# GNN layer: all main-loop source indices held in SBUF, with the GpSimd gather loop unrolled against explicit group places

A Trainium2 kernel in raw Bass, reviewed for correctness before it was run.

## The reference

~~~python
import numpy as np
import jax
import jax.numpy as jnp
def _softmax(x, axis=-1):
    return jax.nn.softmax(x, axis=axis)
def _gelu(x):
    return jax.nn.gelu(x, approximate=True)
def _silu(x):
    return jax.nn.silu(x)
def _sigmoid(x):
    return jax.nn.sigmoid(x)
def _layernorm(x, axis=-1, eps=1e-05):
    m = jnp.mean(x, axis=axis, keepdims=True)
    v = jnp.var(x, axis=axis, keepdims=True)
    return (x - m) / jnp.sqrt(v + eps)
def _scatter_add(tgt, idx, src, axis=0):
    return tgt.at[idx].add(src)
def _segment_sum(src, seg, n):
    return jax.ops.segment_sum(src, seg, n)
kernel_name = 'mk_gnn_preln_d1_gnn_r8_1ac952'
def setup_inputs(seed: int=0):
    np.random.seed(seed)
    _w = jnp.asarray
    def _rec_inputs():
        import jax
        import jax.numpy as jnp
        _gk = jax.random.key(seed)
        x = -8.776e-05 + 1 * jax.random.normal(jax.random.fold_in(_gk, 1), (6250, 128), jnp.float32)
        _s = jax.random.randint(jax.random.fold_in(_gk, 2), (100000,), 0, 6250, jnp.int32)
        _d = jax.random.randint(jax.random.fold_in(_gk, 3), (100000,), 0, 6250, jnp.int32)
        _loop = jnp.arange(6250, dtype=jnp.int32)
        src = jnp.concatenate([_s, _d, _loop])
        dst = jnp.concatenate([_d, _s, _loop])
        _o = jnp.argsort(dst, stable=True)
        src = src[_o]
        dst = dst[_o]
        edge_attr_50 = jax.random.uniform(jax.random.fold_in(_gk, 11), (206250, 50), jnp.float32, 0.0, 1)
        return (x, src, dst, edge_attr_50)
    x, src, dst, edge_attr_50 = _rec_inputs()
    def _L0_gnn_setup():
        import jax, jax.numpy as jnp
        import numpy as np
        N_NODES = 5000
        N_EDGES = 80000
        HIDDEN = 128
        FILTERS = 128
        NG = 50
        def _mlp_params(key, d_in, d_mid, d_out):
            k1, k2 = jax.random.split(key)
            s1 = 1.0 / np.sqrt(d_in)
            s2 = 1.0 / np.sqrt(d_mid)
            return (jax.random.uniform(k1, (d_in, d_mid), jnp.float32, -s1, s1), jnp.zeros((d_mid,), jnp.float32), jax.random.uniform(k2, (d_mid, d_out), jnp.float32, -s2, s2), jnp.zeros((d_out,), jnp.float32))
        key = jax.random.key(seed)
        ks = jax.random.split(key, 6)
        h = jax.random.normal(ks[0], (N_NODES, HIDDEN), jnp.float32)
        edge_index = jax.random.randint(ks[1], (2, N_EDGES), 0, N_NODES, jnp.int64)
        dist_feat = jax.random.uniform(ks[2], (N_EDGES, NG), jnp.float32)
        fw1, fb1, fw2, fb2 = _mlp_params(ks[3], NG, FILTERS, FILTERS)
        aw1, ab1, aw2, ab2 = _mlp_params(ks[4], HIDDEN, FILTERS, FILTERS)
        ow1, ob1, ow2, ob2 = _mlp_params(ks[5], FILTERS, HIDDEN, HIDDEN)
        return {'h': h, 'edge_index': edge_index, 'dist_feat': dist_feat, 'fw1': fw1, 'fb1': fb1, 'fw2': fw2, 'fb2': fb2, 'aw1': aw1, 'ab1': ab1, 'aw2': aw2, 'ab2': ab2, 'ow1': ow1, 'ob1': ob1, 'ow2': ow2, 'ob2': ob2}
    _L0_gnn_all = _L0_gnn_setup()
    _L0_gnn_in = {k: v for k, v in _L0_gnn_all.items() if k in ('fw1', 'fb1', 'fw2', 'fb2', 'aw1', 'ab1', 'aw2', 'ab2', 'ow1', 'ob1', 'ow2', 'ob2')}
    del _L0_gnn_all
    return {'x': x, 'src': src, 'dst': dst, 'edge_attr_50': edge_attr_50, 'L0_gnn_fw1': _L0_gnn_in['fw1'], 'L0_gnn_fb1': _L0_gnn_in['fb1'], 'L0_gnn_fw2': _L0_gnn_in['fw2'], 'L0_gnn_fb2': _L0_gnn_in['fb2'], 'L0_gnn_aw1': _L0_gnn_in['aw1'], 'L0_gnn_ab1': _L0_gnn_in['ab1'], 'L0_gnn_aw2': _L0_gnn_in['aw2'], 'L0_gnn_ab2': _L0_gnn_in['ab2'], 'L0_gnn_ow1': _L0_gnn_in['ow1'], 'L0_gnn_ob1': _L0_gnn_in['ob1'], 'L0_gnn_ow2': _L0_gnn_in['ow2'], 'L0_gnn_ob2': _L0_gnn_in['ob2']}
def reference(x, src, dst, edge_attr_50, L0_gnn_fw1, L0_gnn_fb1, L0_gnn_fw2, L0_gnn_fb2, L0_gnn_aw1, L0_gnn_ab1, L0_gnn_aw2, L0_gnn_ab2, L0_gnn_ow1, L0_gnn_ob1, L0_gnn_ow2, L0_gnn_ob2):
    import jax
    import jax.numpy as jnp
    def _L0_gnn_ref(h, edge_index, dist_feat, fw1, fb1, fw2, fb2, aw1, ab1, aw2, ab2, ow1, ob1, ow2, ob2):
        import jax, jax.numpy as jnp
        import numpy as np
        N_NODES = 5000
        N_EDGES = 80000
        HIDDEN = 128
        FILTERS = 128
        NG = 50
        def _mlp_params(key, d_in, d_mid, d_out):
            k1, k2 = jax.random.split(key)
            s1 = 1.0 / np.sqrt(d_in)
            s2 = 1.0 / np.sqrt(d_mid)
            return (jax.random.uniform(k1, (d_in, d_mid), jnp.float32, -s1, s1), jnp.zeros((d_mid,), jnp.float32), jax.random.uniform(k2, (d_mid, d_out), jnp.float32, -s2, s2), jnp.zeros((d_out,), jnp.float32))
        silu = jax.nn.silu
        src, dst = (edge_index[0], edge_index[1])
        W = silu(dist_feat @ fw1 + fb1) @ fw2 + fb2
        x = silu(h @ aw1 + ab1) @ aw2 + ab2
        msg = W * x[src]
        agg = jax.ops.segment_sum(msg, dst, num_segments=h.shape[0])
        out = silu(agg @ ow1 + ob1) @ ow2 + ob2
        return h + out
    edge_index = jnp.stack([src, dst])
    h = jnp.maximum(_layernorm(x, axis=-1), 0.0)
    x = x + _L0_gnn_ref(h, edge_index, edge_attr_50, L0_gnn_fw1, L0_gnn_fb1, L0_gnn_fw2, L0_gnn_fb2, L0_gnn_aw1, L0_gnn_ab1, L0_gnn_aw2, L0_gnn_ab2, L0_gnn_ow1, L0_gnn_ob1, L0_gnn_ow2, L0_gnn_ob2)
    return x
_drawn_inputs = setup_inputs
def setup_inputs(seed=0):
    import zlib
    import numpy as np
    out = dict(_drawn_inputs(seed))
    spreads = {'L0_gnn_fb1': (0.0, 0.605),
     'L0_gnn_fb2': (0.0, 0.1),
     'L0_gnn_ab1': (0.0, 0.63),
     'L0_gnn_ab2': (0.0, 0.1),
     'L0_gnn_ob1': (0.0, 0.413),
     'L0_gnn_ob2': (0.0, 0.1)}
    factors = {'edge_attr_50': 8.0}
    for name, (base, spread) in spreads.items():
        noise = np.random.default_rng([zlib.crc32(name.encode()), seed]).standard_normal(out[name].shape)
        drawn = base * np.exp(spread * noise) if base else spread * noise
        out[name] = jnp.asarray(drawn.astype(out[name].dtype))
    for name, factor in factors.items():
        out[name] = (out[name] * factor).astype(out[name].dtype)
    return out
~~~

## The kernel before

This version passed the check below.

~~~python
import numpy as np
import concourse.bass as bass
from concourse import mybir
from contextlib import ExitStack
P = 128
F = 128
NG = 50
N_NODES = 6250
N_EDGES = 206250
NODE_TILES = -(-N_NODES // P)
CH = 7
N_CHUNKS = NODE_TILES // CH
CHC = CH * P
STAT_PARTS = ((0, 3), (3, N_CHUNKS))
TPG = 4
GC = TPG * P
EDGE_TILES = -(-N_EDGES // GC) * TPG
GROUPS = EDGE_TILES // TPG
SLOTS = 13
TT = SLOTS * TPG
TURNS = GROUPS // SLOTS - 1
EARLY = TURNS * TT
SLOTS_A = 7
PARTS = ((0, SLOTS_A), (SLOTS_A, SLOTS))
WIN = 64
RW = 512
R_WINDOWS = -(-(N_NODES + 1) // RW)
AGG = max(R_WINDOWS * RW, N_NODES + WIN)
EPS = 1e-5
assert NODE_TILES == N_CHUNKS * CH and GROUPS == (TURNS + 1) * SLOTS
LEGS, LEG_TURNS, LEG_EARLY = N_CHUNKS - 2, 5, 2
LEG_GROUPS = LEG_TURNS * SLOTS + LEG_EARLY
REST_TURNS = SLOTS - 1 - LEGS * LEG_EARLY
LAST_TURNS = TURNS - LEGS * LEG_TURNS - REST_TURNS
LAST_OUT = 4
REST_OUT = NODE_TILES - LEGS * CH - LAST_TURNS * LAST_OUT
assert REST_TURNS > 0 and LAST_TURNS > 0 and 0 < REST_OUT <= CH
OUTPUTS = LEGS + 1 + LAST_TURNS
CHECKPOINTS = [((c + 1) * LEG_TURNS * TT, (c + 1) * CHC) for c in range(LEGS)] + \
    [((TURNS - LAST_TURNS + t) * TT, (LEGS * CH + REST_OUT + t * LAST_OUT) * P) for t in range(LAST_TURNS)]
def main_part(eng, turn, early, output):
    early(0, 0, 1, 0, N_CHUNKS)
    with eng.Fori(0, LEGS) as leg:
        with eng.Fori(0, LEG_TURNS) as t:
            turn(leg * LEG_GROUPS + (t * SLOTS + 1), leg * LEG_TURNS + t)
        mlp = leg * (LEG_EARLY + 1) + (N_CHUNKS + 1)
        early(leg * LEG_GROUPS + (LEG_TURNS * SLOTS + 1), leg * LEG_EARLY + 1, LEG_EARLY, leg + 1, mlp)
        output(leg * LEG_GROUPS + (LEG_GROUPS + 1), leg * CH, CH, leg, mlp + LEG_EARLY)
    at, mlp = LEGS * LEG_GROUPS + 1, N_CHUNKS + 1 + LEGS * (LEG_EARLY + 1)
    with eng.Fori(0, REST_TURNS) as t:
        turn(t * (SLOTS + 1) + at, t + LEGS * LEG_TURNS)
        early(t * (SLOTS + 1) + (at + SLOTS), t + (LEGS * LEG_EARLY + 1), 1, t + (LEGS + 1), t + mlp)
    at += REST_TURNS * (SLOTS + 1)
    mlp += REST_TURNS
    output(at, LEGS * CH, REST_OUT, LEGS, mlp)
    with eng.Fori(0, LAST_TURNS) as t:
        turn(t * SLOTS + at, t + (TURNS - LAST_TURNS))
        output(t * SLOTS + (at + SLOTS), t * LAST_OUT + (LEGS * CH + REST_OUT), LAST_OUT, t + (LEGS + 1),
               t + (mlp + 1))
RING3 = [s % 2 for s in range(SLOTS - 1)] + [2]
RING2 = [s % 2 for s in range(SLOTS)]
def back(ring, s):
    return next(d for d in range(1, SLOTS + 1) if ring[(s - d) % SLOTS] == ring[s])
def done(place, s=0, d=0):
    return place + (SLOTS + 1 + s - d)
def run(c, d=0):
    return c + (3 - d)
def gnn_layer(nc, x, src_t, dst_t, attr_t, fw1, fb1, fw2, fb2, aw1, ab1, aw2, ab2, ow1, ob1, ow2, ob2, out):
    f32, i32, bf16 = mybir.dt.float32, mybir.dt.int32, mybir.dt.bfloat16
    ALU, ACT, AX = mybir.AluOpType, mybir.ActivationFunctionType, mybir.AxisListType
    table = nc.dram_tensor("node_table", [NODE_TILES * P, F], f32).ap()
    x_tiles = x.rearrange("(t p) f -> p t f", p=P)
    out_tiles = out.rearrange("(t p) f -> p t f", p=P)
    table_tiles = table.rearrange("(t p) f -> p t f", p=P)
    with ExitStack() as ctx:
        def sb(name, shape, dt=f32):
            return ctx.enter_context(nc.sbuf_tensor(name, shape, dt))
        def sem(name):
            return ctx.enter_context(nc.semaphore(name))
        ident = sb("ident", [P, P])
        ones = sb("ones", [P, P])
        ones_b = sb("ones_b", [P, P], bf16)
        iota = sb("iota", [P, RW])
        w = {n: sb(n, [a.shape[0], F]) for n, a in
             (("fw1_s", fw1), ("fw2_s", fw2), ("aw1_s", aw1), ("aw2_s", aw2), ("ow1_s", ow1), ("ow2_s", ow2))}
        cols = sb("cols", [P, 3])
        rows = sb("rows", [P, 3, F])
        fb2_part = sb("fb2_part", [P, 3, F], bf16)
        fb2_rest = sb("fb2_rest", [P, 2, F])
        fb2_rows = sb("fb2_rows", [P, TPG, F], bf16)
        xs = sb("xs", [P, NODE_TILES, F])
        hs = sb("hs", [P, 2, CH, F])
        hT = sb("hT", [P, CHC])
        mid = sb("mid", [P, CHC])
        res = sb("res", [P, CH, F])
        stats = sb("stats", [P, TT, 6])
        moments = sb("moments", [P, 4, NODE_TILES])
        dst_i = sb("dst_i", [P, EDGE_TILES], i32)
        first_dst = sb("first_dst", [1, GROUPS])
        rel = sb("rel", [P, EDGE_TILES])
        cover = sb("cover", [P, EDGE_TILES], bf16)
        in_order = sb("in_order", [P, EDGE_TILES], bf16)
        n_well = sb("n_well", [P, 1])
        n_left = sb("n_left", [P, 1], i32)
        agg = sb("agg", [P, AGG])
        src_ab = [sb("src_a", [P, SLOTS_A * TPG], i32), sb("src_b", [P, (SLOTS - SLOTS_A) * TPG], i32)]
        attr = sb("attr", [NG, SLOTS * GC])
        xg = sb("xg", [P, SLOTS, GC])
        hid = sb("hid", [P, 3, GC])
        msg = sb("msg", [P, 3, GC])
        onehot = sb("onehot", [P, 3, TPG, WIN])
        e_src = sb("e_src", [P, TT], i32)
        e_x = sb("e_x", [P, TT, F])
        e_moments = sb("e_moments", [P, 4, TT])
        e_attr = sb("e_attr", [NG, LEG_EARLY, GC])
        e_row = sb("e_row", [P, GC])
        warm = sb("warm", [P, 1])
        r_src = src_ab[0][:, 0:1]
        r_onehot = msg[:, 1, :]
        r_dst = xg[:, 1:5, :].rearrange("p s c -> p (s c)")[:, 0:EDGE_TILES]
        banks = [ctx.enter_context(nc.psum_tensor(f"banks{i}", [P, 1024], f32)) for i in range(4)]
        bank = [banks[i // 2][:, 512 * (i % 2):512 * (i % 2) + 512] for i in range(8)]
        hid_ps, fil_ps, sum_ps = bank[0:3], bank[3:6], bank[6:8]
        l1_ps, tr_ps, l2_ps, misc_ps = banks
        left_ps = sum_ps[1][:, 0:1]
        e_l1_ps, e_tr_ps, e_l2_ps = bank[0], bank[3], bank[4]
        s_node_wts, s_wts, s_cols, s_rows, s_dst = (sem(n) for n in ("s_node_wts", "s_wts", "s_cols", "s_rows", "s_dst"))
        s_x = [sem(f"s_x{i}") for i in range(N_CHUNKS)]
        s_pool, s_set, s_base, s_rel, s_cover, s_left = (
            sem(n) for n in ("s_pool", "s_set", "s_base", "s_rel", "s_cover", "s_left"))
        s_fb2, s_step, s_var, s_std, s_rstd = (sem(n) for n in ("s_fb2", "s_step", "s_var", "s_std", "s_rstd"))
        s_h, s_hx, s_tr, s_hT, s_l1, s_mid, s_l2, s_res = (
            sem(n) for n in ("s_h", "s_hx", "s_tr", "s_hT", "s_l1", "s_mid", "s_l2", "s_res"))
        s_tab, s_out, s_xs = sem("s_tab"), sem("s_out"), sem("s_xs")
        attr_in, src_in = [sem("attr_in_a"), sem("attr_in_b")], [sem("src_in_a"), sem("src_in_b")]
        gathered = [sem(f"gathered{s}") for s in range(SLOTS)]
        slot_taken, hid_sum, hid_done, fil_done, msg_done, win_done, win_added = (
            sem(n) for n in ("slot_taken", "hid_sum", "hid_done", "fil_done", "msg_done", "win_done", "win_added"))
        e_src_in = sem("e_src_in")
        e_attr_in = [sem(f"e_attr_in{r}") for r in range(LEG_EARLY)]
        r_key, r_in, r_gat, r_l1, r_hid, r_fil, r_msg, r_one, r_win, r_add = (
            sem(n) for n in ("r_key", "r_in", "r_gat", "r_l1", "r_hid", "r_fil", "r_msg", "r_one", "r_win", "r_add"))
        a_l1, a_mid, a_l2, a_res, a_out = (sem(n) for n in ("a_l1", "a_mid", "a_l2", "a_res", "a_out"))
        def edges_left(eng):
            eng.wait_ge(s_left, 1)
            return eng.value_load(n_left[0:1, 0:1], min_val=0, max_val=EDGE_TILES * P)
        block = ctx.enter_context(nc.Block())
        @block.sync
        def _(sp):
            sp.dma_start(e_src[:, :], src_t[TURNS, :, :]).then_inc(e_src_in, 16)
            for c in range(N_CHUNKS):
                sp.dma_start(xs[:, c * CH:(c + 1) * CH, :], x_tiles[:, c * CH:(c + 1) * CH, :]).then_inc(s_x[c], 16)
            sp.dma_start(dst_i[:, :], dst_t).then_inc(s_dst, 16)
            for name, a in (("fw1_s", fw1), ("fw2_s", fw2), ("ow1_s", ow1), ("ow2_s", ow2)):
                sp.dma_start(w[name][:, :], a).then_inc(s_wts, 16)
            sp.sem_inc(s_tab, 32)
            with sp.Fori(0, N_CHUNKS) as c:
                sp.wait_ge(s_res, run(c))
                sp.dma_start(table_tiles[:, bass.ds(c * CH, CH), :], res[:, :, :]).then_inc(s_tab, 16)
            def turn(place, n):
                for k, (a, b) in enumerate(PARTS):
                    for s in range(a, b):
                        sp.wait_ge(gathered[s], n * (16 * TPG) + 16 * TPG)
                    sp.dma_start(src_ab[k][:, :], src_t[bass.ds(n, 1), :, a * TPG:b * TPG]
                                 .rearrange("o p j -> p (o j)")).then_inc(src_in[k], 16)
                    sp.wait_ge(hid_sum, done(place, b - 1, SLOTS))
                    sp.dma_start(attr[:, a * GC:b * GC], attr_t[:, bass.ds(n * (SLOTS * GC) + a * GC, (b - a) * GC)])\
                        .then_inc(attr_in[k], 16)
            def early(place, n, count, before, mlp):
                sp.wait_ge(hid_sum, done(place, 0, SLOTS))
                for r in range(count):
                    sp.dma_start(e_attr[:, r, :], attr_t[:, bass.ds(n * GC + (EARLY * P + r * GC), GC)])\
                        .then_inc(e_attr_in[r], 16)
            main_part(sp, turn, early, lambda *_: None)
            n = edges_left(sp)
            with sp.If(n > 0):
                with sp.Fori(0, TURNS + 1) as turn:
                    with sp.Fori(0, TT) as j:
                        t = turn * TT + j
                        sp.wait_ge(r_msg, t + 1)
                        sp.dma_start(r_src, src_t[bass.ds(turn, 1), :, bass.ds(j, 1)].rearrange("o p j -> p (o j)"),
                                     allow_slow_non_contiguous=True).then_inc(r_in, 16)
                        sp.dma_start(attr[:, 0:P], attr_t[:, bass.ds(t * P, P)]).then_inc(r_in, 16)
        @block.gpsimd
        def _(pool):
            pool.memset(ident[:, :], 0.0).then_inc(s_pool, 1)
            pool.iota(iota[:, :], pattern=[[1, RW]], base=0, channel_multiplier=0,
                      allow_small_or_imprecise_dtypes=True).then_inc(s_pool, 1)
            pool.wait_ge(s_pool, 2)
            pool.affine_select(out=ident[:, :], in_=ident[:, :], compare_op=ALU.not_equal, fill=1.0, base=0,
                               pattern=[[-1, P]], channel_multiplier=1).then_inc(s_pool, 1)
            pool.wait_ge(s_pool, 3)
            pool.wait_ge(e_src_in, 16)
            for j in range(TT):
                pool.indirect_dma_start(e_x[:, j, :], None, x[:, :],
                                        bass.IndirectOffsetOnAxis(ap=e_src[:, j:j + 1], axis=0)).then_inc(gathered[j // TPG], 16)
            pool.wait_ge(s_tab, 16 * run(N_CHUNKS - 1))
            def turn(place, n):
                for s in range(SLOTS):
                    k = s // SLOTS_A
                    if s in (0, SLOTS_A):
                        pool.wait_ge(src_in[k], n * 16 + 16)
                    pool.wait_ge(msg_done, done(place, s, SLOTS))
                    pool.sem_inc(slot_taken, 1)
                    for j in range(TPG):
                        col = (s - k * SLOTS_A) * TPG + j
                        pool.indirect_dma_start(xg[:, s, j * P:(j + 1) * P], None, table[:, :],
                                                bass.IndirectOffsetOnAxis(ap=src_ab[k][:, col:col + 1], axis=0))\
                            .then_inc(gathered[s], 16)
            main_part(pool, turn, lambda *_: None, lambda *_: None)
            n = edges_left(pool)
            with pool.If(n > 0):
                with pool.Fori(0, EDGE_TILES) as t:
                    pool.wait_ge(r_in, t * 32 + 32)
                    pool.wait_ge(r_msg, t + 1)
                    pool.sem_inc(slot_taken, 1)
                    pool.indirect_dma_start(xg[:, 0, 0:P], None, table[:, :],
                                            bass.IndirectOffsetOnAxis(ap=r_src, axis=0)).then_inc(r_gat, 16)
        @block.scalar
        def _(act):
            for name, a in (("aw1_s", aw1), ("aw2_s", aw2)):
                act.dma_start(w[name][:, :], a).then_inc(s_node_wts, 16)
            for i, b in enumerate((fb2, ab2, ob2)):
                act.dma_start(rows[:, i, :], b.rearrange("(o f) -> o f", o=1).to_broadcast([P, F])).then_inc(s_rows, 16)
            for i, b in enumerate((fb1, ab1, ob1)):
                act.dma_start(cols[:, i:i + 1], b.rearrange("(f o) -> f o", o=1)).then_inc(s_cols, 16)
            for ahead in (s_h, s_mid, a_mid):
                act.sem_inc(ahead, 2)
            act.sem_inc(s_out, 32)
            act.sem_inc(a_out, 32)
            act.sem_inc(hid_done, SLOTS)
            def deviations(k):
                act.wait_ge(s_var, k + 1)
                m = moments[:, 2, STAT_PARTS[k][0] * CH:STAT_PARTS[k][1] * CH]
                act.activation(m, m, ACT.Sqrt).then_inc(s_std, 1)
            def relu_ln(c, b):
                act.wait_ge(s_tr, run(c, 2))
                act.wait_ge(s_hx, run(c, 2))
                for j in range(CH):
                    t = c * CH + j
                    i = act.activation(hs[:, b, j, :], xs[:, bass.ds(t, 1), :].rearrange("p o f -> p (o f)"), ACT.Relu,
                                       bias=moments[:, 3, bass.ds(t, 1)], scale=moments[:, 2, bass.ds(t, 1)])
                i.then_inc(s_h, 1)
            def silu_mid(mlp, n, bias, summed=s_l1, used=s_l2, mid_done=s_mid):
                act.wait_ge(summed, run(mlp))
                act.wait_ge(used, run(mlp, 1))
                act.activation(mid[:, 0:n], l1_ps[:, 0:n], ACT.Silu, bias=cols[:, bias:bias + 1]).then_inc(mid_done, 1)
            act.wait_ge(s_set, 1)
            act.activation(warm[:, :], ones[:, 0:1], ACT.Sqrt)
            deviations(0)
            act.wait_ge(s_rstd, 1)
            relu_ln(0, 0)
            relu_ln(1, 1)
            deviations(1)
            act.wait_ge(s_cols, 48)
            act.activation(warm[:, :], cols[:, 0:1], ACT.Silu)
            act.wait_ge(s_rstd, 2)
            with act.Fori(0, N_CHUNKS // 2 - 1) as pair:
                for k in range(2):
                    silu_mid(2 * pair + k, CHC, 1)
                    relu_ln(2 * pair + (k + 2), k)
            silu_mid(N_CHUNKS - 3, CHC, 1)
            relu_ln(N_CHUNKS - 1, 0)
            silu_mid(N_CHUNKS - 2, CHC, 1)
            silu_mid(N_CHUNKS - 1, CHC, 1)
            act.wait_ge(s_var, 3)
            act.activation(e_moments[:, 2, :], e_moments[:, 2, :], ACT.Sqrt).then_inc(s_std, 1)
            def silu_hid(place, s, b, d):
                act.wait_ge(hid_sum, done(place, s))
                act.wait_ge(fil_done, done(place, s, d))
                act.activation(hid[:, b, :], hid_ps[b], ACT.Silu, bias=cols[:, 0:1]).then_inc(hid_done, 1)
            def turn(place, n):
                for s in range(SLOTS):
                    silu_hid(place, s, RING3[s], back(RING3, s))
            def relu_early(n, r):
                act.wait_ge(s_tr, run(n, 1 if r == 0 else 2) + N_CHUNKS)
                for j in range(TPG):
                    t = n * TPG + j
                    i = act.activation(hs[:, r % 2, j, :], e_x[:, bass.ds(t, 1), :].rearrange("p o f -> p (o f)"),
                                       ACT.Relu, bias=e_moments[:, 3, bass.ds(t, 1)],
                                       scale=e_moments[:, 2, bass.ds(t, 1)])
                i.then_inc(s_h, 1)
            def early(place, n, count, before, mlp):
                act.wait_ge(s_rstd, 3)
                relu_early(n, 0)
                silu_hid(place, 0, 2, 1)
                for r in range(count):
                    if r + 1 < count:
                        relu_early(n + (r + 1), r + 1)
                    silu_mid(mlp + r, GC, 1)
                    if r + 1 < count:
                        silu_hid(place, r + 1, 2, 1)
            def output(place, first, n, before, mlp):
                silu_mid(mlp, n * P, 2)
                act.wait_ge(s_res, run(mlp))
                act.dma_start(out_tiles[:, bass.ds(first, n), :], res[:, 0:n, :]).then_inc(s_out, 16)
            act.wait_ge(s_hx, run(N_CHUNKS - 1))
            main_part(act, turn, early, output)
            act.wait_ge(s_out, 16 * run(OUTPUTS - 1))
            n = edges_left(act)
            with act.If(n > 0):
                with act.Fori(0, EDGE_TILES) as t:
                    act.wait_ge(r_l1, t + 1)
                    act.activation(hid[:, 0, 0:P], hid_ps[0][:, 0:P], ACT.Silu, bias=cols[:, 0:1]).then_inc(r_hid, 1)
                with act.Fori(0, N_CHUNKS) as c:
                    silu_mid(c, CHC, 2, a_l1, a_l2, a_mid)
                    act.wait_ge(a_res, run(c))
                    act.dma_start(out_tiles[:, bass.ds(c * CH, CH), :], res[:, :, :]).then_inc(a_out, 16)
                act.wait_ge(a_out, 16 * run(N_CHUNKS - 1))
        @block.vector
        def _(dve):
            for ahead in (s_hT, s_hx, s_res, a_res):
                dve.sem_inc(ahead, 2)
            dve.sem_inc(msg_done, SLOTS)
            dve.sem_inc(win_added, SLOTS)
            step = [0]
            def moments_of(st, m):
                def link(i):
                    step[0] += 1
                    i.then_inc(s_step, 1)
                    dve.wait_ge(s_step, step[0])
                link(dve.tensor_tensor(m[:, 0, :], st[:, :, 1], st[:, :, 4], ALU.add))
                link(dve.tensor_tensor(m[:, 1, :], st[:, :, 1], st[:, :, 4], ALU.subtract))
                link(dve.tensor_tensor(m[:, 2, :], st[:, :, 2], st[:, :, 5], ALU.add))
                link(dve.tensor_tensor(m[:, 1, :], m[:, 1, :], m[:, 1, :], ALU.mult))
                link(dve.scalar_tensor_tensor(out=m[:, 2, :], in0=m[:, 1, :], scalar=F / 4.0, in1=m[:, 2, :],
                                              op0=ALU.mult, op1=ALU.add))
                dve.tensor_scalar(m[:, 2, :], m[:, 2, :], 1.0 / F, EPS, ALU.mult, ALU.add).then_inc(s_var, 1)
            def scales_of(m, n_std):
                dve.wait_ge(s_std, n_std)
                dve.reciprocal(m[:, 2, :], m[:, 2, :]).then_inc(s_step, 1)
                step[0] += 1
                dve.wait_ge(s_step, step[0])
                dve.scalar_tensor_tensor(out=m[:, 3, :], in0=m[:, 0, :], scalar=-0.5, in1=m[:, 2, :],
                                         op0=ALU.mult, op1=ALU.mult).then_inc(s_rstd, 1)
            def transposed(c):
                dve.wait_ge(s_tr, run(c))
                dve.wait_ge(s_l1, run(c, 1))
                dve.tensor_copy(hT[:, :], tr_ps[:, 0:CHC]).then_inc(s_hT, 1)
            def add_h(c, b):
                dve.wait_ge(s_h, run(c))
                xc = xs[:, bass.ds(c * CH, CH), :]
                dve.tensor_tensor(xc, xc, hs[:, b, :, :], ALU.add).then_inc(s_hx, 1)
            dve.memset(ones[:, :], 1.0)
            dve.memset(ones_b[:, :], 1.0)
            dve.memset(fb2_rows[:, :, :], 0.0)
            dve.memset(in_order[:, 0:CHECKPOINTS[0][0]], 0.0)
            for (a, least), (b, _) in zip(CHECKPOINTS, CHECKPOINTS[1:] + [(EDGE_TILES, 0)]):
                i = dve.memset(in_order[:, a:b], float(least))
            i.then_inc(s_set, 1)
            for k, (first, last) in enumerate(STAT_PARTS):
                for c in range(first, last):
                    dve.wait_ge(s_x[c], 16)
                    for t in range(c * CH, (c + 1) * CH):
                        i = dve.bn_stats(stats[:, t, :], xs[:, t, :])
                i.then_inc(s_step, 1)
                step[0] += 1
                if k == 1:
                    transposed(0)
                dve.wait_ge(s_step, step[0])
                part = moments[:, :, first * CH:last * CH]
                moments_of(stats[:, first * CH:last * CH, :], part)
                scales_of(part, k + 1)
            def add_bias(c):
                dve.wait_ge(s_l2, run(c))
                dve.wait_ge(s_tab, run(c, 1) * 16)
                dve.tensor_tensor(res[:, :, :], l2_ps[:, 0:CHC].rearrange("p (t f) -> p t f", f=F),
                                  rows[:, 1:2, :].to_broadcast([P, CH, F]), ALU.add).then_inc(s_res, 1)
            dve.wait_ge(s_rows, 48)
            add_h(0, 0)
            with dve.Fori(0, (N_CHUNKS - 1) // 2) as pair:
                for k in range(2):
                    transposed(2 * pair + (k + 1))
                    add_h(2 * pair + (k + 1), (k + 1) % 2)
                    add_bias(2 * pair + k)
            add_bias(N_CHUNKS - 1)
            dve.memset(agg[:, :], 0.0).then_inc(s_set, 1)
            dve.wait_ge(s_dst, 16)
            dve.tensor_copy(first_dst[:, :], dst_i[0:1, :].rearrange("p (g j) -> p g j", j=TPG)[:, :, 0]).then_inc(s_rel, 1)
            dve.tensor_copy(fb2_part[:, 0, :], rows[:, 0, :]).then_inc(s_fb2, 1)
            dve.wait_ge(s_fb2, 1)
            dve.tensor_tensor(fb2_rest[:, 0, :], rows[:, 0, :], fb2_part[:, 0, :], ALU.subtract).then_inc(s_fb2, 1)
            dve.wait_ge(s_fb2, 2)
            dve.tensor_copy(fb2_part[:, 1, :], fb2_rest[:, 0, :]).then_inc(s_fb2, 1)
            dve.wait_ge(s_fb2, 3)
            dve.tensor_tensor(fb2_rest[:, 1, :], fb2_rest[:, 0, :], fb2_part[:, 1, :], ALU.subtract).then_inc(s_fb2, 1)
            dve.wait_ge(s_fb2, 4)
            dve.tensor_copy(fb2_part[:, 2, :], fb2_rest[:, 1, :]).then_inc(s_fb2, 1)
            dve.wait_ge(s_fb2, 5)
            dve.wait_ge(s_set, 1)
            for i in range(3):
                dve.tensor_copy(fb2_rows[32 * i:32 * i + 1, :, :],
                                fb2_part[32 * i:32 * i + 1, i:i + 1, :].to_broadcast([1, TPG, F])).then_inc(s_fb2, 1)
            dve.wait_ge(s_base, 1)
            dve.tensor_tensor(rel[:, :].rearrange("p (g j) -> p g j", j=TPG),
                              dst_i[:, :].rearrange("p (g j) -> p g j", j=TPG),
                              misc_ps[:, 0:GROUPS].rearrange("p (g o) -> p g o", o=1).to_broadcast([P, GROUPS, TPG]),
                              ALU.subtract).then_inc(s_rel, 1)
            dve.wait_ge(s_rel, 2)
            dve.tensor_scalar(cover[:, :], rel[:, :], 0.0, None, ALU.is_ge).then_inc(s_cover, 1)
            dve.wait_ge(s_cover, 1)
            dve.scalar_tensor_tensor(out=cover[:, :], in0=rel[:, :], scalar=float(WIN), in1=cover[:, :],
                                     op0=ALU.is_lt, op1=ALU.mult).then_inc(s_cover, 1)
            dve.tensor_tensor(in_order[:, :], dst_i[:, :], in_order[:, :], ALU.is_ge).then_inc(s_cover, 1)
            dve.wait_ge(s_cover, 3)
            dve.tensor_tensor(in_order[:, :], in_order[:, :], cover[:, :], ALU.mult).then_inc(s_cover, 1)
            dve.wait_ge(s_cover, 4)
            dve.reduce_sum(n_well[:, :], in_order[:, :], AX.X).then_inc(s_cover, 1)
            dve.wait_ge(s_cover, 6)
            dve.tensor_scalar(n_left[:, :], left_ps, -1.0, float(EDGE_TILES * P), ALU.mult,
                              ALU.add).then_inc(s_left, 1)
            for t in range(TT):
                if t % TPG == 0:
                    dve.wait_ge(gathered[t // TPG], 16 * TPG)
                i = dve.bn_stats(stats[:, t, :], e_x[:, t, :])
            i.then_inc(s_step, 1)
            step[0] += 1
            dve.wait_ge(s_step, step[0])
            moments_of(stats, e_moments)
            scales_of(e_moments, 3)
            dve.wait_ge(s_hx, run(N_CHUNKS - 1))
            dve.wait_ge(s_pool, 3)
            dve.wait_ge(s_set, 2)
            dve.wait_ge(s_tab, 16 * run(N_CHUNKS - 1))
            def one_hot(place, s, b, tile, d):
                dve.wait_ge(win_done, done(place, s, d))
                r = rel[:, bass.ds(tile, TPG)].rearrange("p (j o) -> p j o", o=1)
                dve.tensor_tensor(onehot[:, b, :, :],
                                  iota[:, 0:WIN].rearrange("p (o k) -> p o k", o=1).to_broadcast([P, TPG, WIN]),
                                  r.to_broadcast([P, TPG, WIN]), ALU.is_equal)
            def add_window(place, s, k, tile):
                base = dve.value_load(dst_i[0:1, bass.ds(tile, 1)], min_val=0, max_val=N_NODES)
                dve.wait_ge(win_done, done(place, s))
                dve.wait_ge(win_added, done(place, s, 1))
                window = agg[:, bass.ds(base, WIN)]
                dve.tensor_tensor(window, window, sum_ps[k][:, 0:WIN], ALU.add).then_inc(win_added, 1)
            def turn(place, n):
                for s in range(SLOTS):
                    b = RING3[s]
                    one_hot(place, s, b, n * TT + s * TPG, back(RING3, s))
                    dve.wait_ge(gathered[s], n * (16 * TPG) + 32 * TPG)
                    dve.wait_ge(fil_done, done(place, s))
                    dve.tensor_tensor(msg[:, b, :], fil_ps[b], xg[:, s, :], ALU.mult).then_inc(msg_done, 1)
                    if s > 0:
                        add_window(place, s - 1, RING2[s - 1], n * TT + (s - 1) * TPG)
                add_window(place, SLOTS - 1, RING2[SLOTS - 1], n * TT + (SLOTS - 1) * TPG)
            def early_hT(n, mlp):
                dve.wait_ge(s_tr, run(n) + N_CHUNKS)
                dve.wait_ge(s_l1, run(mlp, 1))
                dve.tensor_copy(hT[:, 0:GC], e_tr_ps).then_inc(s_hT, 1)
            def early(place, n, count, before, mlp):
                early_hT(n, mlp)
                for r in range(count):
                    tile = n * TPG + (EARLY + r * TPG)
                    one_hot(place, r, 2, tile, 1)
                    if r + 1 < count:
                        early_hT(n + (r + 1), mlp + (r + 1))
                    dve.wait_ge(s_l2, run(mlp + r))
                    dve.tensor_tensor(e_row[:, :].rearrange("p (j f) -> p j f", f=F),
                                      e_l2_ps.rearrange("p (j f) -> p j f", f=F),
                                      rows[:, 1:2, :].to_broadcast([P, TPG, F]), ALU.add).then_inc(s_res, 1)
                    dve.wait_ge(s_res, run(mlp + r))
                    dve.wait_ge(fil_done, done(place, r))
                    dve.tensor_tensor(msg[:, 2, :], fil_ps[2], e_row[:, :], ALU.mult).then_inc(msg_done, 1)
                    add_window(place, r, 0, tile)
            def output(place, first, n, before, mlp):
                xc = xs[:, bass.ds(first, n), :]
                dve.tensor_tensor(xc, xc, rows[:, 2:3, :].to_broadcast([P, n, F]), ALU.add).then_inc(s_xs, 1)
                dve.wait_ge(s_l2, run(mlp))
                dve.wait_ge(s_out, run(before, 1) * 16)
                dve.wait_ge(s_xs, before + 1)
                dve.tensor_tensor(res[:, 0:n, :], l2_ps[:, 0:n * P].rearrange("p (t f) -> p t f", f=F), xc,
                                  ALU.add).then_inc(s_res, 1)
            main_part(dve, turn, early, output)
            n = edges_left(dve)
            with dve.If(n > 0):
                dve.wait_ge(msg_done, done(GROUPS - 1))
                dve.tensor_scalar(r_dst, cover[:, :], float(-2 * AGG), None, ALU.mult).then_inc(r_key, 1)
                dve.wait_ge(r_key, 1)
                dve.tensor_tensor(r_dst, r_dst, dst_i[:, :], ALU.add).then_inc(r_key, 1)
                dve.wait_ge(r_key, 2)
                dve.wait_ge(win_added, done(GROUPS - 1))
                dve.sem_inc(r_msg, 1)
                dve.sem_inc(r_win, 1)
                with dve.Fori(0, EDGE_TILES) as t:
                    dve.wait_ge(r_gat, t * 16 + 16)
                    dve.wait_ge(r_fil, t + 1)
                    dve.wait_ge(r_win, t * R_WINDOWS + 1)
                    dve.tensor_tensor(msg[:, 0, 0:P], fil_ps[0][:, 0:P], xg[:, 0, 0:P], ALU.mult).then_inc(r_msg, 1)
                    for k in range(R_WINDOWS):
                        dve.wait_ge(r_win, t * R_WINDOWS + (k + 1))
                        dve.tensor_scalar(r_onehot, iota[:, :], float(k * RW), r_dst[:, bass.ds(t, 1)],
                                          ALU.add, ALU.is_equal).then_inc(r_one, 1)
                        dve.wait_ge(r_win, t * R_WINDOWS + (k + 2))
                        dve.tensor_tensor(agg[:, k * RW:(k + 1) * RW], agg[:, k * RW:(k + 1) * RW], sum_ps[0],
                                          ALU.add).then_inc(r_add, 1)
                        dve.wait_ge(r_add, t * R_WINDOWS + (k + 1))
                dve.wait_ge(s_out, 16 * run(OUTPUTS - 1))
                with dve.Fori(0, N_CHUNKS) as c:
                    dve.wait_ge(a_l2, run(c))
                    dve.wait_ge(a_out, run(c, 1) * 16)
                    dve.tensor_tensor(res[:, :, :], l2_ps[:, 0:CHC].rearrange("p (t f) -> p t f", f=F),
                                      xs[:, bass.ds(c * CH, CH), :], ALU.add).then_inc(a_res, 1)
        @block.tensor
        def _(pe):
            def transposes(to, b, n_tiles):
                for j in range(n_tiles):
                    i = pe.transpose(to[:, j * P:(j + 1) * P], hs[:, b, j, :], ident[:, :])
                i.then_inc(s_tr, 1)
            def layer1(src, n_tiles, weights, summed):
                for a in range(0, n_tiles * P, GC):
                    b = min(a + GC, n_tiles * P)
                    i = pe.matmul(l1_ps[:, a:b], weights, src(a, b), start=True, stop=True)
                i.then_inc(summed, 1)
            def layer2(to, n_tiles, weights, summed):
                for j in range(n_tiles):
                    i = pe.matmul(to[:, j * P:(j + 1) * P], mid[:, j * P:(j + 1) * P], weights, start=True, stop=True)
                i.then_inc(summed, 1)
            def node_transposes(c, b):
                pe.wait_ge(s_h, run(c))
                pe.wait_ge(s_hT, run(c, 1))
                transposes(tr_ps, b, CH)
            def node_layer1(c):
                pe.wait_ge(s_hT, run(c))
                pe.wait_ge(s_mid, run(c, 1))
                layer1(lambda a, b: hT[:, a:b], CH, w["aw1_s"][:, :], s_l1)
            def node_layer2(c):
                pe.wait_ge(s_mid, run(c))
                pe.wait_ge(s_res, run(c, 1))
                layer2(l2_ps, CH, w["aw2_s"][:, :], s_l2)
            for ahead in (s_tr, s_l1, s_l2, a_l1, a_l2):
                pe.sem_inc(ahead, 2)
            for ahead in (hid_sum, fil_done, win_done):
                pe.sem_inc(ahead, SLOTS)
            pe.wait_ge(s_pool, 3)
            pe.wait_ge(s_node_wts, 32)
            node_transposes(0, 0)
            with pe.Fori(0, (N_CHUNKS - 1) // 2) as pair:
                for k in range(2):
                    node_layer1(2 * pair + k)
                    node_transposes(2 * pair + (k + 1), (k + 1) % 2)
                    node_layer2(2 * pair + k)
            node_layer1(N_CHUNKS - 1)
            node_layer2(N_CHUNKS - 1)
            pe.wait_ge(s_set, 1)
            pe.wait_ge(s_rel, 1)
            pe.matmul(misc_ps[:, 0:GROUPS], ones[0:1, :], first_dst[:, :], start=True, stop=True).then_inc(s_base, 1)
            pe.wait_ge(s_rel, 2)
            pe.wait_ge(s_res, run(N_CHUNKS - 1))
            pe.wait_ge(s_fb2, 8)
            pe.wait_ge(s_wts, 64)
            pe.wait_ge(s_cover, 5)
            pe.matmul(left_ps, ones[:, :], n_well[:, :], start=True, stop=True).then_inc(s_cover, 1)
            pe.wait_ge(s_left, 1)
            def hidden(place, s, b, features, d):
                pe.wait_ge(hid_done, done(place, s, d))
                pe.matmul(hid_ps[b], w["fw1_s"][:, :], features, start=True, stop=True).then_inc(hid_sum, 1)
            def filters(place, s, b, d):
                pe.wait_ge(msg_done, done(place, s, d))
                pe.wait_ge(hid_done, done(place, s))
                for j in range(TPG):
                    pe.matmul(fil_ps[b][:, j * P:(j + 1) * P], hid[:, b, j * P:(j + 1) * P], w["fw2_s"][:, :],
                              start=(j == 0), stop=False)
                pe.matmul(fil_ps[b], ones_b[:, :], fb2_rows[:, :, :].rearrange("p j f -> p (j f)"), start=False,
                          stop=True).then_inc(fil_done, 1)
            def window(place, s, b, k, d):
                pe.wait_ge(win_added, done(place, s, d))
                pe.wait_ge(msg_done, done(place, s))
                for j in range(TPG):
                    i = pe.matmul(sum_ps[k][:, 0:WIN], msg[:, b, j * P:(j + 1) * P], onehot[:, b, j, :],
                                  start=(j == 0), stop=(j == TPG - 1))
                i.then_inc(win_done, 1)
            def turn_hidden(place, n, s):
                if s in (0, SLOTS_A):
                    pe.wait_ge(attr_in[s // SLOTS_A], n * 16 + 16)
                hidden(place, s, RING3[s], attr[:, s * GC:(s + 1) * GC], back(RING3, s))
            def turn(place, n):
                turn_hidden(place, n, 0)
                for s in range(SLOTS):
                    if s + 1 < SLOTS:
                        turn_hidden(place, n, s + 1)
                    filters(place, s, RING3[s], back(RING3, s))
                    if s > 0:
                        window(place, s - 1, RING3[s - 1], RING2[s - 1], back(RING2, s - 1))
                window(place, SLOTS - 1, RING3[SLOTS - 1], RING2[SLOTS - 1], back(RING2, SLOTS - 1))
            def early_start(place, n, r, before):
                pe.wait_ge(e_attr_in[r], (before - r) * 16 + 16)
                hidden(place, r, 2, e_attr[:, r, :], 1)
                pe.wait_ge(s_h, run(n + r) + N_CHUNKS)
                pe.wait_ge(s_hT, run(n + r, 1) + N_CHUNKS)
                transposes(e_tr_ps, r % 2, TPG)
            def early_layer1(n, mlp):
                pe.wait_ge(s_hT, run(n) + N_CHUNKS)
                pe.wait_ge(s_mid, run(mlp, 1))
                pe.matmul(e_l1_ps, w["aw1_s"][:, :], hT[:, 0:GC], start=True, stop=True).then_inc(s_l1, 1)
            def early(place, n, count, before, mlp):
                early_start(place, n, 0, before)
                early_layer1(n, mlp)
                for r in range(count):
                    filters(place, r, 2, 1)
                    if r + 1 < count:
                        early_start(place, n, r + 1, before)
                    pe.wait_ge(s_mid, run(mlp + r))
                    pe.wait_ge(s_res, run(mlp + r, 1))
                    layer2(e_l2_ps, TPG, w["aw2_s"][:, :], s_l2)
                    if r + 1 < count:
                        early_layer1(n + (r + 1), mlp + (r + 1))
                    window(place, r, 2, 0, 1)
            def output(place, first, n, before, mlp):
                pe.wait_ge(win_added, done(place, 0, 1))
                pe.wait_ge(s_mid, run(mlp, 1))
                layer1(lambda a, b: agg[:, bass.ds(first * P + a, b - a)], n, w["ow1_s"][:, :], s_l1)
                pe.wait_ge(s_mid, run(mlp))
                pe.wait_ge(s_res, run(mlp, 1))
                layer2(l2_ps, n, w["ow2_s"][:, :], s_l2)
                pe.wait_ge(s_res, run(mlp))
            main_part(pe, turn, early, output)
            n = edges_left(pe)
            with pe.If(n > 0):
                with pe.Fori(0, EDGE_TILES) as t:
                    pe.wait_ge(r_in, t * 32 + 32)
                    pe.matmul(hid_ps[0][:, 0:P], w["fw1_s"][:, :], attr[:, 0:P], start=True, stop=True)\
                        .then_inc(r_l1, 1)
                    pe.wait_ge(r_hid, t + 1)
                    pe.wait_ge(r_msg, t + 1)
                    pe.matmul(fil_ps[0][:, 0:P], hid[:, 0, 0:P], w["fw2_s"][:, :], start=True, stop=False)
                    pe.matmul(fil_ps[0][:, 0:P], ones_b[:, :], fb2_rows[:, 0, :], start=False, stop=True)\
                        .then_inc(r_fil, 1)
                    for k in range(R_WINDOWS):
                        pe.wait_ge(r_one, t * R_WINDOWS + (k + 1))
                        pe.matmul(sum_ps[0], msg[:, 0, 0:P], r_onehot, start=True, stop=True).then_inc(r_win, 1)
                pe.wait_ge(r_add, EDGE_TILES * R_WINDOWS)
                with pe.Fori(0, N_CHUNKS) as c:
                    pe.wait_ge(a_mid, run(c, 1))
                    layer1(lambda a, b: agg[:, bass.ds(c * CHC + a, b - a)], CH, w["ow1_s"][:, :], a_l1)
                    pe.wait_ge(a_mid, run(c))
                    pe.wait_ge(a_res, run(c, 1))
                    layer2(l2_ps, CH, w["ow2_s"][:, :], a_l2)
_W = ["fw1", "fb1", "fw2", "fb2", "aw1", "ab1", "aw2", "ab2", "ow1", "ob1", "ow2", "ob2"]
def kernel(x, src, dst, edge_attr_50, **weights):
    import concourse.bacc as bacc
    from concourse.bass_utils import run_bass_kernel_spmd
    pad = EDGE_TILES * P - N_EDGES
    src_p = np.concatenate([np.asarray(src), np.zeros(pad, np.asarray(src).dtype)])
    dst_p = np.concatenate([np.asarray(dst), np.full(pad, N_NODES, np.asarray(dst).dtype)])
    attr = np.zeros((NG, EDGE_TILES * P), np.asarray(edge_attr_50).dtype)
    attr[:, :N_EDGES] = np.asarray(edge_attr_50).T
    xp = np.zeros((NODE_TILES * P, F), np.asarray(x).dtype)
    xp[:N_NODES] = np.asarray(x)
    arrays = {
        "x": xp,
        "src": np.ascontiguousarray(src_p.reshape(TURNS + 1, TT, P).transpose(0, 2, 1)),
        "dst": np.ascontiguousarray(dst_p.reshape(EDGE_TILES, P).T),
        "attr": attr,
    }
    for n in _W:
        arrays[n] = np.ascontiguousarray(np.asarray(weights["L0_gnn_" + n]))
    nc = bacc.Bacc("TRN2", target_bir_lowering=False, num_devices=1)
    args = [nc.dram_tensor("in_" + n, a.shape, mybir.dt.from_np(a.dtype), kind="ExternalInput").ap()
            for n, a in arrays.items()]
    out = nc.dram_tensor("out", (NODE_TILES * P, F), mybir.dt.float32, kind="ExternalOutput").ap()
    gnn_layer(nc, *args, out)
    r = run_bass_kernel_spmd(nc, [{"in_" + n: a for n, a in arrays.items()}], core_ids=[0])
    return r.results[0]["out"][:N_NODES]
~~~

## The change

The per-turn reload of source indices in two halves is replaced by one load of all 30 turns into a resident `src` tile, so SP no longer has to wait for gathers before refilling indices. GpSimd's gather loop becomes a static Python loop over `main_places()`. It waits only for the exact earlier group that used the same `xg` slot, so gathers can run a full ring of 13 slots ahead, across the early groups and outputs. The fallback path gets its own one-column `r_src` tile, because the old index tile it aliased is gone.

~~~diff
--- before.py
+++ after.py
@@ -56,8 +56,17 @@
     with eng.Fori(0, LAST_TURNS) as t:
         turn(t * SLOTS + at, t + (TURNS - LAST_TURNS))
         output(t * SLOTS + (at + SLOTS), t * LAST_OUT + (LEGS * CH + REST_OUT), LAST_OUT, t + (LEGS + 1),
                t + (mlp + 1))
+def main_places():
+    place = 1
+    for turn in range(TURNS):
+        yield from range(place, place + SLOTS)
+        place += SLOTS
+        if turn < LEGS * LEG_TURNS:
+            place += LEG_EARLY if turn % LEG_TURNS == LEG_TURNS - 1 else 0
+        elif turn < LEGS * LEG_TURNS + REST_TURNS:
+            place += 1
 RING3 = [s % 2 for s in range(SLOTS - 1)] + [2]
 RING2 = [s % 2 for s in range(SLOTS)]
 def back(ring, s):
     return next(d for d in range(1, SLOTS + 1) if ring[(s - d) % SLOTS] == ring[s])
@@ -102,9 +111,10 @@
         in_order = sb("in_order", [P, EDGE_TILES], bf16)
         n_well = sb("n_well", [P, 1])
         n_left = sb("n_left", [P, 1], i32)
         agg = sb("agg", [P, AGG])
-        src_ab = [sb("src_a", [P, SLOTS_A * TPG], i32), sb("src_b", [P, (SLOTS - SLOTS_A) * TPG], i32)]
+        src = sb("src", [P, TURNS * TT], i32)
+        r_src = sb("r_src", [P, 1], i32)
         attr = sb("attr", [NG, SLOTS * GC])
         xg = sb("xg", [P, SLOTS, GC])
         hid = sb("hid", [P, 3, GC])
         msg = sb("msg", [P, 3, GC])
@@ -114,9 +124,8 @@
         e_moments = sb("e_moments", [P, 4, TT])
         e_attr = sb("e_attr", [NG, LEG_EARLY, GC])
         e_row = sb("e_row", [P, GC])
         warm = sb("warm", [P, 1])
-        r_src = src_ab[0][:, 0:1]
         r_onehot = msg[:, 1, :]
         r_dst = xg[:, 1:5, :].rearrange("p s c -> p (s c)")[:, 0:EDGE_TILES]
         banks = [ctx.enter_context(nc.psum_tensor(f"banks{i}", [P, 1024], f32)) for i in range(4)]
         bank = [banks[i // 2][:, 512 * (i % 2):512 * (i % 2) + 512] for i in range(8)]
@@ -131,9 +140,9 @@
         s_fb2, s_step, s_var, s_std, s_rstd = (sem(n) for n in ("s_fb2", "s_step", "s_var", "s_std", "s_rstd"))
         s_h, s_hx, s_tr, s_hT, s_l1, s_mid, s_l2, s_res = (
             sem(n) for n in ("s_h", "s_hx", "s_tr", "s_hT", "s_l1", "s_mid", "s_l2", "s_res"))
         s_tab, s_out, s_xs = sem("s_tab"), sem("s_out"), sem("s_xs")
-        attr_in, src_in = [sem("attr_in_a"), sem("attr_in_b")], [sem("src_in_a"), sem("src_in_b")]
+        attr_in, src_in = [sem("attr_in_a"), sem("attr_in_b")], sem("src_in")
         gathered = [sem(f"gathered{s}") for s in range(SLOTS)]
         slot_taken, hid_sum, hid_done, fil_done, msg_done, win_done, win_added = (
             sem(n) for n in ("slot_taken", "hid_sum", "hid_done", "fil_done", "msg_done", "win_done", "win_added"))
         e_src_in = sem("e_src_in")
@@ -152,18 +161,16 @@
                 sp.dma_start(xs[:, c * CH:(c + 1) * CH, :], x_tiles[:, c * CH:(c + 1) * CH, :]).then_inc(s_x[c], 16)
             sp.dma_start(dst_i[:, :], dst_t).then_inc(s_dst, 16)
             for name, a in (("fw1_s", fw1), ("fw2_s", fw2), ("ow1_s", ow1), ("ow2_s", ow2)):
                 sp.dma_start(w[name][:, :], a).then_inc(s_wts, 16)
+            sp.dma_start(src[:, :].rearrange("p (t j) -> p t j", j=TT),
+                         src_t[0:TURNS, :, :].rearrange("t p j -> p t j")).then_inc(src_in, 16)
             sp.sem_inc(s_tab, 32)
             with sp.Fori(0, N_CHUNKS) as c:
                 sp.wait_ge(s_res, run(c))
                 sp.dma_start(table_tiles[:, bass.ds(c * CH, CH), :], res[:, :, :]).then_inc(s_tab, 16)
             def turn(place, n):
                 for k, (a, b) in enumerate(PARTS):
-                    for s in range(a, b):
-                        sp.wait_ge(gathered[s], n * (16 * TPG) + 16 * TPG)
-                    sp.dma_start(src_ab[k][:, :], src_t[bass.ds(n, 1), :, a * TPG:b * TPG]
-                                 .rearrange("o p j -> p (o j)")).then_inc(src_in[k], 16)
                     sp.wait_ge(hid_sum, done(place, b - 1, SLOTS))
                     sp.dma_start(attr[:, a * GC:b * GC], attr_t[:, bass.ds(n * (SLOTS * GC) + a * GC, (b - a) * GC)])\
                         .then_inc(attr_in[k], 16)
             def early(place, n, count, before, mlp):
@@ -177,9 +184,9 @@
                 with sp.Fori(0, TURNS + 1) as turn:
                     with sp.Fori(0, TT) as j:
                         t = turn * TT + j
                         sp.wait_ge(r_msg, t + 1)
-                        sp.dma_start(r_src, src_t[bass.ds(turn, 1), :, bass.ds(j, 1)].rearrange("o p j -> p (o j)"),
+                        sp.dma_start(r_src[:, :], src_t[bass.ds(turn, 1), :, bass.ds(j, 1)].rearrange("o p j -> p (o j)"),
                                      allow_slow_non_contiguous=True).then_inc(r_in, 16)
                         sp.dma_start(attr[:, 0:P], attr_t[:, bass.ds(t * P, P)]).then_inc(r_in, 16)
         @block.gpsimd
         def _(pool):
@@ -194,29 +201,27 @@
             for j in range(TT):
                 pool.indirect_dma_start(e_x[:, j, :], None, x[:, :],
                                         bass.IndirectOffsetOnAxis(ap=e_src[:, j:j + 1], axis=0)).then_inc(gathered[j // TPG], 16)
             pool.wait_ge(s_tab, 16 * run(N_CHUNKS - 1))
-            def turn(place, n):
-                for s in range(SLOTS):
-                    k = s // SLOTS_A
-                    if s in (0, SLOTS_A):
-                        pool.wait_ge(src_in[k], n * 16 + 16)
-                    pool.wait_ge(msg_done, done(place, s, SLOTS))
-                    pool.sem_inc(slot_taken, 1)
-                    for j in range(TPG):
-                        col = (s - k * SLOTS_A) * TPG + j
-                        pool.indirect_dma_start(xg[:, s, j * P:(j + 1) * P], None, table[:, :],
-                                                bass.IndirectOffsetOnAxis(ap=src_ab[k][:, col:col + 1], axis=0))\
-                            .then_inc(gathered[s], 16)
-            main_part(pool, turn, lambda *_: None, lambda *_: None)
+            pool.wait_ge(src_in, 16)
+            for s in range(SLOTS):
+                pool.wait_ge(gathered[s], 16 * TPG)
+            places = list(main_places())
+            for g, place in enumerate(places):
+                if g >= SLOTS:
+                    pool.wait_ge(msg_done, done(places[g - SLOTS]))
+                for j in range(TPG):
+                    pool.indirect_dma_start(xg[:, g % SLOTS, j * P:(j + 1) * P], None, table[:, :],
+                                            bass.IndirectOffsetOnAxis(ap=src[:, g * TPG + j:g * TPG + j + 1], axis=0))\
+                        .then_inc(gathered[g % SLOTS], 16)
             n = edges_left(pool)
             with pool.If(n > 0):
                 with pool.Fori(0, EDGE_TILES) as t:
                     pool.wait_ge(r_in, t * 32 + 32)
                     pool.wait_ge(r_msg, t + 1)
                     pool.sem_inc(slot_taken, 1)
                     pool.indirect_dma_start(xg[:, 0, 0:P], None, table[:, :],
-                                            bass.IndirectOffsetOnAxis(ap=r_src, axis=0)).then_inc(r_gat, 16)
+                                            bass.IndirectOffsetOnAxis(ap=r_src[:, 0:1], axis=0)).then_inc(r_gat, 16)
         @block.scalar
         def _(act):
             for name, a in (("aw1_s", aw1), ("aw2_s", aw2)):
                 act.dma_start(w[name][:, :], a).then_inc(s_node_wts, 16)
~~~

## The check

The check is the build for the chip, then a run in the instruction-level simulator with its race detector on. The run must end, and the outputs must be finite and agree with the reference within bounds. The ways it can end:

A. it passes
B. a data race: two accesses to the same memory (SBUF, PSUM or DRAM) that nothing orders, a PSUM bank conflict among them
C. a semaphore race: a wait that different increments can meet, or an increment or clear that is not ordered with a wait and can change what the wait sees
D. deadlock or hang: instructions wait on each other for ever, whether the build finds the cycle, the simulator stops, or the run times out
E. NaN or inf turns up in an output or on the way
F. wrong values: finite, but they differ from the reference by more than the check allows
G. a read of memory that was never written or still holds another tile's data, or an access out of bounds
H. the build refuses the kernel: no space, an operand or instruction that the hardware rules do not allow, or a check of the builder such as low-precision accumulation
I. the chip stops the program with an error

## The review, before the run

**Constants.** EDGE_TILES = 1612, GROUPS = 403, SLOTS = 13, TT = 52, TURNS = 30. LEGS = 5 with LEG_GROUPS = 67, REST_TURNS = 2, LAST_TURNS = 3.

**Place numbering.** The other engines still use `main_part`. A leg's turns start at 67·leg + 1 + 13t. The rest turns start at 336 and 350, and the last turns at 364, 377 and 390. `main_places()` yields 1, 14, 27, 40, 53, then adds 2 and continues at 68. After five legs it stands at 336, adds 1 after each of turns 25 and 26, and reaches 364. It yields 390 places, the last being 402. The two agree everywhere.

**`xg` reuse.** DVE reads `xg[:, s, :]` in the multiply that increments `msg_done`. That semaphore starts at 13 and only DVE raises it, so group p leaves it at p + 14, which is `done(p)`. The new wait `done(places[g - SLOTS])` names the previous user of slot g % 13. The old wait could name a later group, so the new one is looser but sufficient. The first wait is at g = 13, for `done(1)` = 15. The first 13 groups write fresh slots. Early groups use `e_row`, not `xg`.

**`gathered` semaphores.** The first 64 counts belong to the `e_x` gathers. The removed SP wait used to keep turn 0's increments behind them. Its replacement is `pool.wait_ge(gathered[s], 16 * TPG)` for all 13 slots before any main gather. DVE's wait for 64 therefore cannot be met by a mixture. In turn n, DVE waits for 64n + 128, and the next increments on that slot follow DVE's `msg_done`. All waits are for complete multiples of 64, so partial DMA counts do not matter.

**`src`.** One DMA writes it, `src_in` reaches 16 once, and GpSimd waits for 16 before the first use. Nothing rewrites it. Column g·4 + j equals n·52 + s·4 + j, the old index. The DRAM view `t p j -> p t j` gives [128, 30, 52] on both sides with 208-byte runs. That is 240 data descriptors per engine, far below the HWDGE limit.

**SP without the gather waits.** The `attr` refill is still guarded by `hid_sum`. Part A waits for place + 7 and part B for place + 13, which cover PE's last read of the half when turns are 13, 14 or 15 places apart. `e_attr` and the table stores keep their own waits.

**Progress.** GpSimd waits only on earlier groups, and DVE waits on gathers already issued for its group. SP's index reload leaves the dependency chain, so no new cycle appears. At most 13 slots, or 52 gathers, are outstanding, as before.

**`slot_taken`.** Nothing waits on it. Dropping it in the main loop puts a fixed-value wait directly before an indirect DMA. The `e_src_in` wait before the `e_x` gathers already has that shape.

**Fallback.** `r_src` has the same writer, reader and `r_in`/`r_msg` handshake as before, now in separate memory. The name `src` is shadowed only by the parameter of `layer1`, which is harmless.

**SBUF space, the place that deserves the least trust.** The large tiles are `agg`, `attr`, `xg` and `e_x` at 26624 bytes each and `xs` at 25088. `dst_i` and `rel` take 6448 each and `src` 6240. Everything sums to 212056 bytes per partition, or about 212288 with 32-byte padding. The Trainium skill's SBUF page puts the usable space at about 208 KiB, which is 212992 bytes. About 700 bytes remain, enough for a few small constants. The old version used about 206.2 kB, so its pass does not settle this, but the arithmetic fits.

**Numerics.** Operands and the order of all sums are unchanged.

Chances: A 87%, B 3%, C 2%, D 2%, E 0.5%, F 1%, G 1%, H 3%, I 0.5%.

Forecast: A

## The result

The version passed the check. It also gave the right result on a Trainium2 chip.

## An earlier try

An earlier version of this change failed with a semaphore race:

~~~text
SemaphoreRace: DVE (I-6762) waits for semaphore $137 gathered0 >= 64, which can be met by Pool (I-273) (incremented it to 16), Pool (I-276) (incremented it to 32), Pool (I-279) (incremented it to 48), Pool (I-282) (incremented it to 64) and also by Pool (I-431) (incremented it to 80), Pool (I-434) (incremented it to 96), Pool (I-437) (incremented it to 112), Pool (I-440) (incremented it to 128): on hardware the wait may pass after either.
~~~

From that version to this one:

~~~diff
--- before.py
+++ after.py
@@ -203,6 +203,8 @@
                                         bass.IndirectOffsetOnAxis(ap=e_src[:, j:j + 1], axis=0)).then_inc(gathered[j // TPG], 16)
             pool.wait_ge(s_tab, 16 * run(N_CHUNKS - 1))
             pool.wait_ge(src_in, 16)
+            for s in range(SLOTS):
+                pool.wait_ge(gathered[s], 16 * TPG)
             places = list(main_places())
             for g, place in enumerate(places):
                 if g >= SLOTS:
~~~

## Why

The riskiest place is the semaphore `gathered[s]`, because two different sets of gathers share it. The first 52 gathers write `e_x` and raise `gathered[j // TPG]`, four per slot, so each slot reaches 64. The main gathers then raise the same semaphores further. DVE reads `e_x` after `dve.wait_ge(gathered[t // TPG], 16 * TPG)`.

The earlier try settles this place. It lacked only the two lines `for s in range(SLOTS):` and `pool.wait_ge(gathered[s], 16 * TPG)`, and it failed with a semaphore race on `gathered0 >= 64`. The increments to 16, 32, 48 and 64 are the four `e_x` gathers of slot 0. Those to 80 through 128 are the next four on that semaphore, which are group g = 0. Without the wait, increments of main gathers could fill a count that an unfinished `e_x` gather had not yet paid.

The version before the change had this ordering by a detour. In the first turn, SP waited for `gathered[s]` at 64 before loading the indices, and GpSimd waited for that load through `src_in[k]`. Making `src` resident removed both steps, and the new wait on GpSimd puts the order back directly. No main gather is issued until all 13 semaphores hold their full 64.

Later rounds need no such line. DVE waits in turn n for `n * (16 * TPG) + 32 * TPG`, which is 128 in turn 0. The next gathers on the same slot come after `pool.wait_ge(msg_done, done(places[g - SLOTS]))`. DVE raises `msg_done` for that earlier group only after passing its own `gathered` wait, so the later increments cannot feed it.

The same wait protects `xg[:, g % SLOTS, ...]`. `msg_done` starts at 13 and group p leaves it at p + 14, which is `done(p)`. The first waiting group is g = 13, at place 14, and it waits for `done(1)` = 15, when group 1 has been multiplied out of slot 0.

The wait names the right group only if `main_places()` agrees with the places the other engines compute in `main_part`. It yields 1, 14, 27, 40 and 53 as turn starts in the first leg, then skips two early places and continues at 68. The other engines compute 67 + 1 = 68 there. Had the skip been left out, g = 65 would be listed at 66. Group g = 78 would then wait for 80 instead of 82, and could overwrite slot 0 before the message at place 68 was formed (not run).

`src` is written by one DMA, and GpSimd waits `pool.wait_ge(src_in, 16)` before using it. Column g·4 + j is the same as n·52 + s·4 + j, so the indices are unchanged.

The `attr` refill keeps its own guard, `sp.wait_ge(hid_sum, done(place, b - 1, SLOTS))`. It equals place + 7 for the first half and place + 13 for the second, so PE has read the half before it is replaced.

Space was tight: the tiles add up to 212056 bytes per partition before padding, and the build accepted them.

The evidence leaves some things open. No run shows whether the branch `n > 0` was taken, so the separate `r_src` tile rests on reading alone. No run removed any other wait, and nothing shown measures speed.

## On a chip

The simulator's message counts each gather as one step of 16. The Trainium skill's "DMA: Bandwidth & Descriptors" page says a chip DMA's engines each add their own part, so with two DMAs in flight on one semaphore a wait can pass before the earlier one has fully landed. This version also gave the right result on a Trainium2 chip, which does not show whether every timing was met.

## The review in hindsight

The review was right, and the deciding step was its paragraph on `gathered`. It says of the removed SP wait, "Its replacement is `pool.wait_ge(gathered[s], 16 * TPG)` for all 13 slots before any main gather", and concludes that DVE's wait for 64 "cannot be met by a mixture". The earlier try, which lacked exactly that wait, failed with exactly that mixture.

The place counts and the argument that later increments follow `msg_done` also hold against the code.

One choice of emphasis can be questioned. The review gave SBUF space the least trust, although its own sum, which was right, already fitted. The reused semaphore, whose old ordering ran through the deleted SP code, was the more fragile place, and the correct verdict depended on two lines there.

## What to carry to other kernels

When a change deletes a load or a wait, list every order that passed through it, including those for semaphores it did not visibly own. If two phases raise the same semaphore and something waits for the first phase's count, check what holds back the second phase's DMAs until that full count is reached. When a loop is unrolled against explicit sequence numbers, check that the list matches the other engines' numbering at every point where the stride changes.
